# A change to a kernel

A Trainium2 kernel in raw Bass. Each change is traced through the code before it is run; then its result is given, and at the end why.

## The inputs

The reference program's inputs, by name, type and shape:

~~~text
x: float32 [100000, 32]
src: int32 [50000]
dst: int32 [50000]
edge_attr_16: float32 [50000, 16]
edge_weight: float32 [50000]
L1_gnn_w: float32 [4, 32, 32]
L1_gnn_fc_w: float32 [1, 64]
L1_gnn_fc_b: float32 [1]
L1_gnn_bias: float32 [32]
L2_gnn_W1: float32 [80, 56]
L2_gnn_b1: float32 [56]
L2_gnn_W2: float32 [56, 32]
L2_gnn_b2: float32 [32]
~~~

## The kernel

This version passes the check below. Parts that the changes do not touch are left out, as marked.

~~~python
from contextlib import ExitStack
import numpy as np
import concourse.bass as bass
from concourse import mybir
ALU = mybir.AluOpType
ACT = mybir.ActivationFunctionType
AX = mybir.AxisListType
F32 = mybir.dt.float32
F16 = mybir.dt.float16
I32 = mybir.dt.int32
P = 128
N = 100000
E = 50000
F = 32
H = 4
A = 16
MID = 56
C = 14
T = 392
CHUNKS = T // C
TURNS = CHUNKS // 2
EP = P * T
ROWS = 784
NP = P * ROWS
NC = ROWS // CHUNKS
# ... lines 26 to 28 left out
RW = 36
WS, WD = 3, 2 + A
M2 = 64
CAT = 2 * F + A + 1
BIG = 1.5e38
SKIP = 200000.0
assert T % (2 * C) == 0 and EP >= E and NP >= N and PADKEY >= N and (2 * C) % 4 == 0
def build_gnn(nc, x, src, dst, attr, ew, w, fc_w, fc_b, bias, W1, b1, W2, b2, out):
# ... lines 37 to 43 left out
    with ExitStack() as ctx:
        def sb(name, shape, dt=F32):
            return ctx.enter_context(nc.sbuf_tensor(name, shape, dt))
        def sem(name):
            return ctx.enter_context(nc.semaphore(name))
# ... lines 49 to 51 left out
        before = sb("before", [P, P], F16)
# ... lines 53 to 56 left out
        onesT = sb("onesT", [P, T])
# ... lines 58 to 63 left out
        X = sb("X", [P, T, F])
        SEG = sb("SEG", [P, T + 1, F])
# ... lines 66 to 74 left out
        mark, inner_row = high, key_i
        ew_sb = sb("ew_sb", [P, T])
        keyf = sb("keyf", [P, T])
        same = [sb(f"same{k}", [P, T]) for k in range(2)]
        whole = [sb(f"whole{k}", [P, T]) for k in range(2)]
# ... lines 80 to 84 left out
        dst_row = [sb(f"dst_row{k}", [P, T], I32) for k in range(2)]
        out_row = [sb(f"out_row{k}", [P, T], I32) for k in range(2)]
        a_src = sb("a_src", [P, H, T])
        a_dst = sb("a_dst", [P, H, T])
        seg_flat = SEG[:, :, :].rearrange("p t f -> p (t f)")
        back, own_score = (seg_flat[:, q * H * T:(q + 1) * H * T].rearrange("p (h t) -> p h t", h=H)
                           for q in range(2))
        fore = seg_flat[:, 2 * H * T:2 * H * T + H * (T + 1)].rearrange("p (h t) -> p h t", h=H)
        onehot = [sb(f"onehot{i}", [P, T], F16) for i in range(4)]
        half_i = sb("half_i", [P, 2], I32)
# ... lines 95 to 107 stand in the diff
        int_c = sb("int_c", [P, 2, C], I32)
# ... lines 109 to 116 stand in the diff
        std = sb("std", [P, 3 * C])
        cen = sb("cen", [P, NC, F])
        cen_flat = cen[:, :, :].rearrange("p c f -> p (c f)")
        sqr = sb("sqr", [P, NC, F])
        both = sb("both", [P, 2 * C, F])
        ha, hb = both[:, 0:C, :], both[:, C:2 * C, :]
        a_dst_flat = a_dst[:, :, :].rearrange("p h t -> p (h t)")
# ... lines 124 to 130 stand in the diff
        prod = node_in_all[:, :, :].rearrange("p b n -> p (b n)")[:, 0:C * H * F]\
            .rearrange("p (c h f) -> p c h f", h=H, f=F)
        node_out = [sb(f"node_out{b}", [P, NC, F]) for b in range(2)]
# ... lines 134 to 137 left out
        dst_prev = sb("dst_prev", [P, 1], I32)
        dst_next = sb("dst_next", [P, 1], I32)
        disorder = sb("disorder", [P, 1])
        unsorted = sb("unsorted", [1, 1], I32)
        fix = sb("fix", [P, RW])
        fix_c = sb("fix_c", [P, RW])
        fix_row = sb("fix_row", [P, 1], I32)
        fix_h = sb("fix_h", [P, 1, F])
# ... lines 146 to 151 stand in the diff
        endsT = sb("endsT", [F, 2, P])
        carryT = sb("carryT", [F, P + 1])
        carryT_back = sb("carryT_back", [F, P])
        carry = sb("carry", [P, F])
        carry_back = sb("carry_back", [P, F])
        hist_ps = ctx.enter_context(nc.psum_tensor("hist_ps", [P, 512], F32))
        count_ps = [ctx.enter_context(nc.psum_tensor(f"count_ps{b}", [P, 512], F32)) for b in range(2)]
        turn_ps = [ctx.enter_context(nc.psum_tensor(f"turn_ps{b}", [P, 512], F32)) for b in range(2)]
        y_ps = ctx.enter_context(nc.psum_tensor("y_ps", [P, 512], F32))
        hid_ps = ctx.enter_context(nc.psum_tensor("hid_ps", [P, 512], F32))
        y_banks = [y_ps, hid_ps]
        turn_banks = [turn_ps[0], turn_ps[1], count_ps[0], count_ps[1]]
        hid_banks = [hid_ps, hist_ps]
        carry_ps = ctx.enter_context(nc.psum_tensor("carry_ps", [P, 512], F32))
        turns = {e: sem(f"turns_{e}") for e in ("dve", "act", "pool", "sp", "pe")}
        dve_chain = sem("dve_chain")
# ... lines 168 to 178 left out
        disorder_ready, disorder_sum, unsorted_ready = sem("disorder_ready"), sem("disorder_sum"), sem("unsorted_ready")
        sorted_used, edges_loaded = sem("sorted_used"), sem("edges_loaded")
        q_used, q_last, fix_ready, fix_written = sem("q_used"), sem("q_last"), sem("fix_ready"), sem("fix_written")
# ... lines 182 to 187 left out
        gathers = {n: sems(f"gather_{n}_") for n in ("l0", "l1", "l2", "l3")}
        scatters = {n: sems(f"scatter_{n}_") for n in ("l0", "l1", "l2", "l3")}
# ... lines 190 to 198 left out
        turned, copied = sem("turned"), sem("copied")
        attr_loaded, attr_used = sems("attr_loaded"), sems("attr_used")
        cat_ready, cat_used, hid_ready, hid_copied = sem("cat_ready"), sem("cat_used"), sem("hid_ready"), sem("hid_copied")
        x2_ready, x2_copied = sem("x2_ready"), sem("x2_copied")
        node_loaded, node_used, node_ready, node_stored = (
            sems("node_loaded"), sems("node_used"), sems("node_ready"), sems("node_stored"))
# ... lines 205 to 209 left out
        def take(eng, s, n=1):
            eng.wait_ge(s, n)
            eng.sem_inc(s, -n)
# ... lines 213 to 215 left out
        def dst_unsorted(eng):
            eng.wait_ge(unsorted_ready, 1)
            return eng.value_load(unsorted[0:1, 0:1], min_val=0, max_val=1) != 0
        block = ctx.enter_context(nc.Block())
        GROUPS = [(0, 4), (4, 8), (8, 12), (12, 14)]
        @block.gpsimd
        def _(pool):
            nc.gpsimd.iota(digits_row[:, :], [[1, T]], base=0, channel_multiplier=0,
                           allow_small_or_imprecise_dtypes=True)
            nc.gpsimd.iota(half_i[:, :], [[0, 2]], base=0, channel_multiplier=1)
            nc.gpsimd.memset(ident[:, :], 0.0)
            nc.gpsimd.memset(before[:, :], 1.0)
            nc.gpsimd.memset(rest[:, :], 1.0)
            nc.gpsimd.memset(ones16[:, :], 1.0)
# ... lines 230 to 237 stand in the diff
                                    base=0, pattern=[[-1, P]], channel_multiplier=1).then_inc(consts_iota, 1)
            nc.gpsimd.affine_select(out=before[:, :], in_=before[:, :], compare_op=ALU.is_ge, fill=0.0,
                                    base=-1, pattern=[[1, P]], channel_multiplier=-1).then_inc(consts_iota, 1)
            nc.gpsimd.affine_select(out=rest[:, :], in_=rest[:, :], compare_op=ALU.is_ge, fill=0.0,
                                    base=0, pattern=[[-1, P]], channel_multiplier=1).then_inc(consts_iota, 1)
            nc.gpsimd.affine_select(out=first_row[:, :], in_=first_row[:, :], compare_op=ALU.is_ge, fill=0.0,
                                    base=0, pattern=[[0, P]], channel_multiplier=-1).then_inc(consts_iota, 1)
# ... lines 245 to 247 left out
            def gather(b, way, table, width, s):
                for j in range(C):
                    pool.indirect_dma_start(
                        got[b][:, (way * C + j) * width:(way * C + j + 1) * width], None, table,
                        bass.IndirectOffsetOnAxis(ap=row_c[b][:, way, j:j + 1], axis=0),
                        bounds_check=N - 1, oob_is_err=False).then_inc(s, 16)
            def scatter(b, table, data, width, s, bound):
                for j in range(C):
                    pool.indirect_dma_start(
                        table, bass.IndirectOffsetOnAxis(ap=row_c[b][:, 2, j:j + 1], axis=0),
                        data[:, j * width:(j + 1) * width], None,
                        bounds_check=bound, oob_is_err=False).then_inc(s, 16)
            def sort(k, W):
                for n in range(2):
                    with pool.Fori(0, TURNS) as i:
                        for b in range(2):
                            take(pool, rows_ready[b])
                            take(pool, pay_ready[b])
                            scatter(b, (mid_table, edge_table)[n][k],
                                    put[b][:, :], W,
                                    sort_scatter[2 * k + n][b], EP - 1)
                    for b in range(2):
                        pool.wait_ge(sort_scatter[2 * k + n][b], PRIME + 16 * C * TURNS)
                    pool.sem_inc(pass_written, 1)
# ... lines 272 to 274 left out
            for layer, (table, width, ways, target, wide) in enumerate((
# ... lines 276 to 282 left out
                def scatter_chunk(b):
                    take(pool, put_ready[b])
                    scatter(b, target, put[b][:, :], wide, scatters[name][b], N - 1)
                if layer in (0, 3):
# ... lines 287 to 289 left out
                    with pool.Fori(0, TURNS - 1) as i:
# ... lines 291 to 295 left out
                else:
                    with pool.Fori(0, TURNS) as i:
                        for b in range(2):
                            gather_chunk(b)
                    if layer == 2:
                        pool.wait_ge(nodes_done, 1)
# ... lines 302 to 313 stand in the diff
        @block.sync
        def _(sp):
            sp.dma_start(key_i[:, :], src.rearrange("(p t) -> p t", t=T)).then_inc(edges_in, 16)
            sp.dma_start(ew_sb[:, :], ew.rearrange("(p t) -> p t", t=T)).then_inc(edges_in, 16)
            sp.dma_start(dst_row[1][:, :], dst.rearrange("(p t) -> p t", t=T)).then_inc(edges_in, 16)
            sp.dma_start(src_row[1][:, :], src.rearrange("(p t) -> p t", t=T)).then_inc(edges_in, 16)
            sp.wait_ge(staging_set, 1)
            sp.dma_start(dst_prev[1:P, :], dst.rearrange("(p t) -> p t", t=T)[0:P - 1, T - 1:T],
                         allow_slow_non_contiguous=True).then_inc(edges_in, 16)
            sp.dma_start(dst_next[0:P - 1, :], dst.rearrange("(p t) -> p t", t=T)[1:P, 0:1],
# ... lines 324 to 329 left out
            for q in (0, M2):
                sp.dma_start(W1_sb[0:CAT - 1, q:q + MID], W1).then_inc(consts_load, 16)
                sp.dma_start(W1_sb[CAT - 1:CAT, q:q + MID], b1.rearrange("(a n) -> a n", a=1)).then_inc(consts_load, 16)
                sp.dma_start(W2_sb[q:q + MID, :], W2).then_inc(consts_load, 16)
            sp.dma_start(W2_sb[MID:MID + 1, :], b2.rearrange("(a n) -> a n", a=1)).then_inc(consts_load, 16)
# ... lines 335 to 340 left out
            with sp.Fori(0, TURNS) as i:
                for b in range(2):
                    c = i * 2 + b
                    take(sp, init_out[b], 32)
                    sp.dma_start(node_out[b][:, :, :], xv[:, bass.ts(c, NC), :]).then_inc(init_in[b], 16)
                    take(sp, init_padded[b])
                    sp.dma_start(x1v[:, bass.ts(c, NC), :], node_out[b][:, :, :]).then_inc(init_out[b], 16)
                    sp.dma_start(x2v[:, bass.ts(c, NC), :], node_in[b][:, :, :]).then_inc(init_out[b], 16)
# ... lines 349 to 380 left out
            with sp.Fori(0, TURNS) as i:
                for b in range(2):
                    take(sp, h1_ready[b])
                    sp.dma_start(h1v[:, i * 2 + b, :], put[b][:, 0:C * F]).then_inc(h1_stored[b], 16)
# ... lines 385 to 393 left out
            with sp.Fori(0, TURNS) as i:
                for b in range(2):
                    c = i * 2 + b
                    take(sp, attr_used[b])
                    sp.dma_start(attr_c[b][:, :, :], av[:, bass.ts(c, C), :]).then_inc(attr_loaded[b], 16)
                    take(sp, node_used[b])
                    sp.dma_start(node_in[b][:, :, :], x2v[:, bass.ts(c, NC), :]).then_inc(node_loaded[b], 16)
            sp.wait_ge(layer_done, 4)
        @block.scalar
        def _(act):
            act.wait_ge(staging_set, 2)
            act.wait_ge(consts_iota, 5)
            def sort(k, W):
                for n in range(2):
                    take(act, pay_made)
                    with act.Fori(0, TURNS) as i:
                        for b in range(2):
                            landed(act, "act", sort_scatter[2 * k + n][b], i * (16 * C) + PRIME)
                            pc = put[b][:, 0:C * W].rearrange("p (c w) -> p c w", w=W)
                            nc.scalar.activation(pc, PAY[k][:, bass.ts(i * 2 + b, C), :], ACT.Copy).then_inc(pay_ready[b], 1)
                            if k == 0 and n == 0:
                                take(act, init_in[b], 16)
                                nc.scalar.activation(node_in[b][:, :, 0:F], node_out[b][:, :, :], ACT.Copy)\
                                    .then_inc(init_padded[b], 1)
            sort(0, WS)
            with act.If(dst_unsorted(act)):
                act.wait_ge(attr_in, 16)
                act.wait_ge(sorted_used, 1)
                nc.scalar.activation(PAY[1][:, :, 2:WD], scan_in.rearrange("p (t a) -> p t a", a=A),
                                     ACT.Copy).then_inc(attr_copied, 1)
                sort(1, WD)
            def root(n, m=1):
                for _ in range(m):
                    take(act, var_ready)
                    nc.scalar.activation(std[:, 0:n], var[:, 0:n], ACT.Sqrt).then_inc(std_ready, 1)
            with act.Fori(0, TURNS) as i:
                for b in range(2):
                    root(2 * C)
                    root(C)
            root(1)
            with act.Fori(0, TURNS) as i:
                root(C, 2)
# ... lines 436 to 439 left out
            with act.Fori(0, TURNS) as i:
                for b in range(2):
                    for g, (j0, j1) in enumerate(GROUPS):
                        take(act, turned)
# ... lines 444 to 446 left out
                        nc.scalar.activation(qT[g % 2][:, 0:(j1 - j0) * P], turn_ps[g % 2][:, 0:(j1 - j0) * P],
                                             ACT.Copy).then_inc(copied, 1)
# ... lines 449 to 489 stand in the diff
            with act.Fori(0, TURNS) as i:
                root(C, 2)
        @block.tensor
        def _(pe):
            pe.wait_ge(consts_iota, 5)
            pe.wait_ge(consts_dve, 1)
            def turn_ends(ways=1):
                take(pe, ends_ready)
                nc.tensor.transpose(carry_ps[0:F, 0:P], ends[:, 0, :], ident[:, :])
                nc.tensor.transpose(carry_ps[0:F, P:2 * P], ends[:, 1, :], ident[:, :]).then_inc(ends_turned, 1)
                take(pe, carry_ready)
                for q in range(ways):
# ... lines 502 to 511 stand in the diff
                        for q in range(0, T, 8):
                            t = nc.tensor.matmul(carry_ps[:, 0:P], hot16[0][:, q:q + 8, :].rearrange("p t a -> p (t a)"),
# ... lines 514 to 519 stand in the diff
                    take(pe, base_ready)
                    if n == 0:
                        nc.tensor.matmul(hist_ps[:, 0:HIGH], ones16[:, :], high_hot[1][:, 0:HIGH], start=True,
                                         stop=True).then_inc(high_free, 2)
                    for q in range(2):
                        nc.tensor.matmul(count_ps[q][:, 0:R], first_row[:, :], base[:, 0:R], start=True, stop=True,
                                         skip_group_check=True)
                    with pe.Fori(0, TURNS) as i:
                        for j in range(2 * C):
                            pe.wait_ge(rank_hot, j + 1)
                            nc.tensor.matmul(count_ps[j % 2][:, 0:R], before[:, :], onehot[j % 4][:, 0:R],
                                             start=False, stop=True, skip_group_check=True).then_inc(rank_ready, 1)
                            pe.wait_ge(rank_read, j + 1)
                            nc.tensor.matmul(count_ps[1 - j % 2][:, 0:R], rest[:, :], onehot[(j - 1) % 4][:, 0:R],
                                             start=False, stop=True, skip_group_check=True).then_inc(rank_free, 1)
                            nc.tensor.matmul(count_ps[1 - j % 2][:, 0:R], ones16[:, :], onehot[j % 4][:, 0:R],
                                             start=False, stop=True, skip_group_check=True).then_inc(rank_done, 1)
                            if n == 0:
                                pe.wait_ge(high_hot_ready, j + 1)
                                nc.tensor.matmul(hist_ps[:, 0:HIGH], ones16[:, :], high_hot[j % 2][:, 0:HIGH],
                                                 start=False, stop=True, skip_group_check=True).then_inc(high_free, 1)
                        if n == 0:
# ... lines 542 to 550 stand in the diff
            turn_ends(2)
            turn_ends(2)
            turn_ends(2)
            pe.wait_ge(consts_load, 16 * 11)
            with pe.Fori(0, TURNS) as i:
                for b in range(2):
                    take(pe, q_ready)
                    def turn(g):
                        j0, j1 = GROUPS[g]
# ... lines 560 to 562 left out
                        t.then_inc(turned, 1)
                    turn(0)
                    take(pe, y_used)
                    for g, (j0, j1) in enumerate(GROUPS):
                        if g < 3:
                            turn(g + 1)
                        pe.wait_ge(copied, g + 1)
# ... lines 570 to 573 left out
                    pe.sem_inc(copied, -4)
            turn_ends()
            with pe.Fori(0, TURNS) as i:
                for b in range(2):
                    take(pe, cat_ready)
                    for g, (j0, j1) in enumerate(GROUPS):
# ... lines 580 to 582 left out
                        t.then_inc(turned, 1)
                    def hidden(g):
                        n = (GROUPS[g][1] - GROUPS[g][0]) * P
                        pe.wait_ge(copied, g + 1)
                        nc.tensor.matmul(hid_banks[g % 2][:, 0:n], W1_sb[:, :], catT[g % 2][:, 0:n], start=True,
                                         stop=True, skip_group_check=True).then_inc(hid_ready, 1)
                    hidden(0)
                    take(pe, y_used)
                    for g, (j0, j1) in enumerate(GROUPS):
                        if g < 3:
                            hidden(g + 1)
                        pe.wait_ge(hid_copied, g + 1)
# ... lines 595 to 598 left out
                    pe.sem_inc(copied, -4)
                    pe.sem_inc(hid_copied, -4)
# ... lines 601 to 603 left out
        def _(dve):
            v = nc.vector
            chain = [0]
            def link(ins):
                chain[0] += 1
                ins.then_inc(dve_chain, 1)
                dve.wait_ge(dve_chain, chain[0])
            def chain_end():
                if chain[0]:
                    dve.sem_inc(dve_chain, -chain[0])
                chain[0] = 0
            def per_row(a, n, f=F):
                return a.unsqueeze(2).to_broadcast([P, n, f])
            def per_feature(a, n, f=F):
                return a.unsqueeze(1).to_broadcast([P, n, f])
# ... lines 619 to 625 left out
            def scale(n):
                link(v.tensor_tensor(cen[:, 0:n, :], cen[:, 0:n, :], per_row(std[:, 0:n], n), ALU.mult))
            def layernorm_relu(src_ap, dst_ap, n):
                center(src_ap, n)
                root(n)
                scale(n)
                link(v.tensor_scalar(dst_ap, cen[:, 0:n, :], 0.0, None, ALU.max))
            def root(n):
                dve.sem_inc(var_ready, 1)
                take(dve, std_ready)
                link(v.reciprocal(std[:, 0:n], std[:, 0:n]))
            link(v.memset(dst_prev[:, :], -1))
            link(v.memset(dst_next[:, :], -1))
# ... lines 639 to 641 left out
            link(v.memset(edge_prev[0][:, :], -1.0))
            link(v.memset(edge_next[0][:, :], -1.0))
            dve.sem_inc(staging_set, 1)
            link(v.memset(onesT[:, :], 1.0))
            link(v.memset(fix[:, :], 0.0))
# ... lines 647 to 649 left out
            link(v.tensor_scalar(half_i[:, 1:2], half_i[:, 1:2], 15, None, ALU.bitwise_and))
            link(v.tensor_copy(half_f[:, :], half_i[:, :]))
            link(v.tensor_scalar(block_mask[:, :], digits_row[:, 0:8], half_f[:, 0:1], None, ALU.is_equal))
# ... lines 653 to 669 stand in the diff
                link(v.tensor_copy(ends[:, 0, 0:f], values))
                v.tensor_copy(ends[:, 1, 0:f], factors.to_broadcast([P, f])).then_inc(dve_chain, 1)
# ... lines 672 to 682 left out
                link(v.tensor_copy(endsT[:, :, :], carry_ps[0:F, 0:2 * P].rearrange("f (a p) -> f a p", a=2)))
                if op == ALU.max:
                    link(v.tensor_scalar(endsT[:, 1, :], endsT[:, 1, :], -1.0, BIG, ALU.add, ALU.mult))
# ... lines 686 to 695 left out
                if back:
                    v.tensor_copy(carry_back[:, :], carry_ps[:, 256 + F:256 + 2 * F]).then_inc(dve_chain, 1)
                    chain[0] += 1
                link(v.tensor_copy(carry[:, :], carry_ps[:, 256:256 + F]))
            def first_places(R, q_hist):
# ... lines 701 to 706 stand in the diff
                        dve.sem_inc(pay_made, 1)
                        whole_i = out_row[k]
# ... lines 709 to 714 left out
                        for q, (half, half_int) in enumerate(((junk, whole_i), (hist_sb, key_i))):
                            link(v.tensor_copy(half[:, :], half_int[:, :]))
# ... lines 717 to 729 stand in the diff
                    else:
                        take(dve, high_free, 2)
# ... lines 732 to 741 left out
                    chain_end()
                    with dve.Fori(0, TURNS) as i:
                        for b in range(2):
                            link(v.tensor_scalar(digit_c[:, :], digit[:, bass.ts(i * 2 + b, C)], 1.0, None, ALU.mult))
# ... lines 746 to 836 left out
            def passed(name, b, i, ways):
                landed(dve, "dve", gathers[name][b], (i + 1) * (16 * C * ways))
# ... lines 839 to 849 left out
            def gather_loop(name, sides, body, after=None):
                chain_end()
                with dve.Fori(0, TURNS - 1) as i:
# ... lines 853 to 858 left out
                    chain_end()
                for b in range(2):
                    passed(name, b, TURNS - 1, len(sides))
                    body(b, TURNS - 1)
                    if after:
                        after(b, TURNS - 1)
                chain_end()
            def find_fixes(k):
                link(v.tensor_tensor(mark[:, :], last[k][:, :], whole[k][:, :], ALU.mult))
                link(v.tensor_copy(junk[:, :], out_row[k][:, :]))
                link(v.tensor_tensor(hist_sb[:, :], junk[:, :], mark[:, :], ALU.mult))
                link(v.tensor_reduce(sums[:, 0:1], hist_sb[:, :], AX.X, ALU.add))
                link(v.tensor_reduce(sums[:, 1:2], mark[:, :], AX.X, ALU.add))
                link(v.tensor_scalar(sums[:, 1:2], sums[:, 1:2], -SKIP, SKIP, ALU.mult, ALU.add))
                link(v.tensor_tensor(sums[:, 0:1], sums[:, 0:1], sums[:, 1:2], ALU.add))
                link(v.tensor_copy(fix_row[:, :], sums[:, 0:1]))
# ... lines 875 to 880 stand in the diff
                link(v.tensor_copy(row_c[b][:, 2, :], inner_row[:, bass.ts(c, C)]))
# ... lines 882 to 891 stand in the diff
                c = i * 2 + b
                layernorm_relu(rows_of(b, 0, 2), both[:, :, :], 2 * C)
                link(v.tensor_tensor(X[:, bass.ts(c, C), :], rows_of(b, 1), per_row(onesT[:, 0:C], C), ALU.mult))
                link(v.tensor_tensor(ha[:, :, :], ha[:, :, :], hb[:, :, :], ALU.subtract))
                link(v.tensor_tensor(ha[:, :, :], ha[:, :, :], per_row(ew_sb[:, bass.ts(c, C)], C), ALU.mult))
                scan_chunk(c, ha, same[0][:, bass.ts(c, C)], ALU.mult, ALU.add)
            l0_sides = [(0, dst_row[0]), (1, src_row[0])]
# ... lines 899 to 901 left out
            find_fixes(0)
            dve.wait_ge(consts_load, 16 * 11)
            for h in range(H):
                dve.sem_inc(w_used, 1)
                take(dve, w_loaded, 16)
                for side in range(2):
                    link(v.tensor_tensor(w_prod, w_head, per_feature(fcw_sb[:, side * F:(side + 1) * F], F), ALU.mult))
# ... lines 909 to 924 left out
            dve.sem_inc(fix_ready, 1)
# ... lines 926 to 958 left out
            def l1_gathered(b, i):
                c = i * 2 + b
                rows = put[b][:, 0:C * F].rearrange("p (c w) -> p c w", w=F)
# ... lines 962 to 1032 left out
            with dve.Fori(0, TURNS - 1) as i:
# ... lines 1034 to 1037 left out
                chain_end()
            for b in range(2):
                take(dve, q_used)
                if b == 0:
                    weigh(1, CHUNKS - 1)
                l1_put(b, CHUNKS - 2 + b, TURNS - 1)
            take(dve, y_used)
            carries(ALU.add, SEG[:, T, :], whole[0][:, T - 1:T], F)
            link(v.tensor_tensor(fix[:, 0:F], fix[:, 0:F], carry[:, :], ALU.add))
            link(v.tensor_tensor(fix[:, 0:F], fix[:, 0:F], carry_l0[:, :], ALU.add))
            dve.sem_inc(fix_ready, 1)
            chain_end()
            neutral_column(-BIG)
            dve.wait_ge(layer_done, 2)
            l2_sides = [(0, src_row[1]), (1, dst_row[1])]
            first_rows(l2_sides)
            for b in range(2):
# ... lines 1055 to 1064 stand in the diff
                link(v.tensor_tensor(both[:, :, :], rows[:, :, 0:F], per_feature(bias_sb[:, :], 2 * C), ALU.add))
                dve.sem_inc(x2_ready, 1)
                center(both[:, :, :], 2 * C)
                link(v.tensor_scalar(var[:, 2 * C:3 * C], rows[:, 0:C, F], 1.0, None, ALU.max))
                root(3 * C)
                link(v.tensor_scalar(more[:, bass.ts(c, C)], std[:, 2 * C:3 * C], 1.0, None, ALU.mult))
                scale(2 * C)
                take(dve, cat_used)
                for side in range(2):
                    link(v.tensor_scalar(cat[:, :, side * F:(side + 1) * F], cen[:, side * C:(side + 1) * C, :],
                                         0.0, None, ALU.max))
                take(dve, attr_loaded[b], 16)
                link(v.tensor_copy(cat[:, :, 2 * F:2 * F + A], attr_c[b][:, :, :]))
                dve.sem_inc(attr_used[b], 1)
                dve.sem_inc(cat_ready, 1)
                take(dve, x2_copied)
            def l2_maxima(c):
                take(dve, y_ready)
                scan_chunk(c, y_ps[:, 0:C * F].rearrange("p (c w) -> p c w", w=F), digit[:, bass.ts(c, C)],
                           ALU.add, ALU.max)
                dve.sem_inc(y_used, 1)
            def l2_nodes(b):
                take(dve, node_loaded[b], 16)
                take(dve, node_stored[b], 32)
                link(v.tensor_tensor(node_out[b][:, :, :], node_in[b][:, :, 0:F], per_feature(bias_sb[:, :], NC), ALU.add))
                dve.sem_inc(node_used[b], 1)
                center(node_out[b][:, :, :], NC)
                root(NC)
                scale(NC)
                link(v.scalar_tensor_tensor(out=node_out[b][:, :, :], in0=cen[:, 0:NC, :], scalar=0.0,
                                            in1=node_out[b][:, :, :], op0=ALU.max, op1=ALU.add))
                dve.sem_inc(node_ready[b], 1)
            l2_nodes(0)
            passed("l2", 0, 0, 2)
            l2_edges(0, 0)
            give_rows(0, 2, l2_sides)
            chain_end()
            with dve.Fori(0, TURNS - 2) as i:
                for b in (1, 0):
                    c = i * 2 + (1 if b else 2)
                    l2_nodes(b)
                    passed("l2", b, i if b else i + 1, 2)
                    l2_edges(b, c)
# ... lines 1108 to 1114 stand in the diff
                if c + 2 < CHUNKS:
# ... lines 1116 to 1161 stand in the diff
                link(v.tensor_tensor(ha, ha, per_row(more[:, bass.ts(c, C)], C), ALU.mult))
                scan_chunk(c, ha, same[1][:, bass.ts(c, C)], ALU.mult, ALU.add)
            def l3_put(b, i):
                def rows_made(c, rows):
                    link(v.tensor_tensor(ha, SEG[:, bass.ds(c * C + 1, C), :], per_row(deg[1][:, bass.ts(c, C)], C),
                                         ALU.mult))
                    link(v.tensor_tensor(rows, ha, X[:, bass.ts(c, C), :], ALU.add))
                put_inner("l3", b, i, F, rows_made)
            gather_loop("l3", [(0, src_row[1])], l3_gathered, l3_put)
            carries(ALU.add, SEG[:, T, :], whole[1][:, T - 1:T], F)
            link(v.scalar_tensor_tensor(out=fix[:, 0:F], in0=carry[:, :], scalar=fix_std[:, 0:1], in1=fix[:, 0:F],
                                        op0=ALU.mult, op1=ALU.add))
            dve.sem_inc(fix_ready, 1)
# ... lines 1175 to 1199 left out
~~~

## The check

Each version is built for the chip and then run in the instruction-level simulator with its race detector on. The run must end, and the outputs must be finite and agree with the reference within bounds. A version can fail by a data race, a semaphore race, a deadlock, NaN or inf, wrong values, a read of memory that it has not written, or a refusal by the build. The simulator fills memory that was never written with NaN and refuses most reads of bytes that still belong to an earlier tile.

## Change 1, to the kernel above

~~~diff
--- before.py
+++ after.py
@@ -95,13 +95,13 @@
         half_f = sb("half_f", [P, 2])
         block_mask = sb("block_mask", [P, 8])
         place_mask = sb("place_mask", [P, 16])
-        pairs = sb("pairs", [P, 8, 16])
         pair_sums = sb("pair_sums", [P, 16])
         spread16 = sb("spread16", [P, 16, 16])
         high_hot = [sb(f"high_hot{i}", [P, HIGH + 1], F16) for i in range(2)]
         digit_c = sb("digit_c", [P, C])
         high_c = sb("high_c", [P, C])
         base = sb("base", [P, T])
+        pairs = base[:, 0:P].rearrange("p (k b) -> p k b", b=16)
         hist_sb = sb("hist_sb", [P, T])
         junk = sb("junk", [P, T])
         rank_c = sb("rank_c", [P, C])
@@ -109,8 +109,8 @@
         flt_c = sb("flt_c", [P, 2, C])
         row_c = [sb(f"row_c{b}", [P, 3, C], I32) for b in range(2)]
         got = [sb(f"got{b}", [P, 2 * C * RW]) for b in range(2)]
-        put_all = [sb(f"put{b}", [P, 4 * P]) for b in range(2)]
-        put = [a[:, 0:C * RW] for a in put_all]
+        put = [sb(f"put{b}", [P, C * RW]) for b in range(2)]
+        hidT = [sb(f"hidT{b}", [P, 4 * P]) for b in range(2)]
         attr_c = [sb(f"attr_c{b}", [P, C, A]) for b in range(2)]
         sums = sb("sums", [P, NC])
         var = sb("var", [P, 3 * C])
@@ -124,7 +124,6 @@
         a_src_flat = a_src[:, :, :].rearrange("p h t -> p (h t)")
         cat = a_dst_flat[:, 0:C * CAT].rearrange("p (c k) -> p c k", k=CAT)
         catT = [a_src_flat[0:CAT, q * 4 * P:(q + 1) * 4 * P] for q in range(2)]
-        hidT = [a[0:2 * M2, :] for a in put_all]
         qT = [a_src_flat[:, q * 4 * P:(q + 1) * 4 * P] for q in range(2)]
         node_in_all = sb("node_in", [P, 2, NC * RW])
         node_in = [node_in_all[:, b, :].rearrange("p (r w) -> p r w", w=RW) for b in range(2)]
@@ -146,6 +145,9 @@
         fix_score = sb("fix_score", [P, H, 1])
         fix_std = sb("fix_std", [P, 1])
         carry_l0 = sb("carry_l0", [P, F])
+        fix_x2 = sb("fix_x2", [P, F])
+        fix_max = sb("fix_max", [P, F])
+        gain_l2 = sb("gain_l2", [P, F])
         edge_prev = [sb(f"edge_prev{k}", [P, 1]) for k in range(2)]
         edge_next = [sb(f"edge_next{k}", [P, 1]) for k in range(2)]
         ends = sb("ends", [P, 2, F])
@@ -230,8 +232,9 @@
             nc.gpsimd.memset(first_row[:, :], 1.0)
             for b in range(2):
                 nc.gpsimd.memset(got[b][:, :], 0.0)
-                nc.gpsimd.memset(put_all[b][:, :], 0.0)
+                nc.gpsimd.memset(put[b][:, :], 0.0)
                 nc.gpsimd.memset(node_in[b][:, :, :], 0.0)
+                nc.gpsimd.memset(hidT[b][:, :], 1.0)
             pool.drain().then_inc(consts_iota, 1)
             pool.wait_ge(consts_iota, 1)
             nc.gpsimd.affine_select(out=ident[:, :], in_=ident[:, :], compare_op=ALU.not_equal, fill=1.0,
@@ -302,12 +305,11 @@
                     with pool.Fori(0, TURNS) as i:
                         for b in range(2):
                             scatter_chunk(b)
-                if layer != 2:
-                    take(pool, fix_ready)
-                    pool.indirect_dma_start(target, bass.IndirectOffsetOnAxis(ap=fix_row[:, 0:1], axis=0),
-                                            fix[:, 0:wide], None, bounds_check=N - 1, oob_is_err=False)\
-                        .then_inc(fix_written, 16)
-                    pool.wait_ge(fix_written, 16 * {0: 1, 1: 2, 3: 3}[layer])
+                take(pool, fix_ready)
+                pool.indirect_dma_start(target, bass.IndirectOffsetOnAxis(ap=fix_row[:, 0:1], axis=0),
+                                        fix[:, 0:wide], None, bounds_check=N - 1, oob_is_err=False)\
+                    .then_inc(fix_written, 16)
+                pool.wait_ge(fix_written, 16 * (layer + 1))
                 for b in range(2):
                     pool.wait_ge(scatters[name][b], PRIME + 16 * C * TURNS)
                 pool.sem_inc(layer_done, 1)
@@ -449,41 +451,49 @@
             x3v = x3_table.rearrange("(p r) f -> p r f", p=P)
             ov = out.rearrange("(p r) f -> p r f", p=P)
             act.sem_inc(cat_used, 1)
-            with act.Fori(0, TURNS) as i:
-                for b in range(2):
-                    c = i * 2 + b
-                    root(NC)
-                    take(act, node_ready[b])
-                    act.dma_start(x3v[:, bass.ts(c, NC), :], node_out[b][:, :, :]).then_inc(node_stored[b], 16)
-                    act.dma_start(ov[:, bass.ts(c, NC), :], node_out[b][:, :, :]).then_inc(node_stored[b], 16)
-                    take(act, x2_ready)
-                    nc.scalar.activation(X[:, bass.ts(c, C), :], hb, ACT.Copy).then_inc(x2_copied, 1)
-                    root(3 * C)
-                    def copy_cat(g):
-                        n = (GROUPS[g][1] - GROUPS[g][0]) * P
-                        pe_bank = turn_banks[g]
-                        act.wait_ge(turned, g + 1)
-                        nc.scalar.activation(catT[g % 2][:, 0:n], pe_bank[0:CAT, 0:n], ACT.Copy).then_inc(copied, 1)
-                    def copy_hid(g):
-                        n = (GROUPS[g][1] - GROUPS[g][0]) * P
-                        act.wait_ge(hid_ready, g + 1)
-                        nc.scalar.activation(hidT[g % 2][0:MID, 0:n], hid_banks[g % 2][0:MID, 0:n], ACT.Relu, scale=0.99)
-                        nc.scalar.activation(hidT[g % 2][M2:M2 + MID, 0:n], hid_banks[g % 2][M2:M2 + MID, 0:n],
-                                             ACT.Copy, scale=0.01).then_inc(hid_copied, 1)
-                    copy_cat(0)
-                    copy_cat(1)
-                    for g in range(4):
-                        copy_hid(g)
-                        if g < 2:
-                            copy_cat(g + 2)
-                        if g == 1:
-                            act.sem_inc(cat_used, 1)
-                    act.sem_inc(turned, -4)
-                    act.sem_inc(hid_ready, -4)
+            def l2_nodes(b, c):
+                root(NC)
+                take(act, node_ready[b])
+                act.dma_start(x3v[:, bass.ts(c, NC), :], node_out[b][:, :, :]).then_inc(node_stored[b], 16)
+                act.dma_start(ov[:, bass.ts(c, NC), :], node_out[b][:, :, :]).then_inc(node_stored[b], 16)
+            def copy_cat(g):
+                n = (GROUPS[g][1] - GROUPS[g][0]) * P
+                act.wait_ge(turned, g + 1)
+                nc.scalar.activation(catT[g % 2][:, 0:n], turn_banks[g][0:CAT, 0:n], ACT.Copy).then_inc(copied, 1)
+            def copy_hid(g):
+                n = (GROUPS[g][1] - GROUPS[g][0]) * P
+                act.wait_ge(hid_ready, g + 1)
+                nc.scalar.activation(hidT[g % 2][0:MID, 0:n], hid_banks[g % 2][0:MID, 0:n], ACT.Relu, scale=0.99)
+                nc.scalar.activation(hidT[g % 2][M2:M2 + MID, 0:n], hid_banks[g % 2][M2:M2 + MID, 0:n],
+                                     ACT.Copy, scale=0.01).then_inc(hid_copied, 1)
+            def l2_edges(c):
+                take(act, x2_ready)
+                nc.scalar.activation(X[:, bass.ts(c, C), :], hb, ACT.Copy).then_inc(x2_copied, 1)
+                root(3 * C)
+                copy_cat(0)
+                copy_cat(1)
+                for g in range(4):
+                    copy_hid(g)
+                    if g < 2:
+                        copy_cat(g + 2)
+                    if g == 1:
+                        act.sem_inc(cat_used, 1)
+                act.sem_inc(turned, -4)
+                act.sem_inc(hid_ready, -4)
+            with act.Fori(0, TURNS - 1) as i:
+                for b in range(2):
+                    l2_nodes(b, i * 2 + b)
+                    l2_edges(i * 2 + b)
+            l2_nodes(0, CHUNKS - 2)
+            l2_edges(CHUNKS - 2)
+            l2_nodes(1, CHUNKS - 1)
+            root(C)
             for b in range(2):
                 take(act, node_stored[b], 32)
             act.sem_inc(nodes_done, 1)
-            with act.Fori(0, TURNS) as i:
+            root(C)
+            l2_edges(CHUNKS - 1)
+            with act.Fori(1, TURNS) as i:
                 root(C, 2)
             take(act, deg_ready)
             nc.scalar.activation(deg[1][:, :], deg[1][:, :], ACT.Sqrt).then_inc(deg_rooted, 1)
@@ -502,10 +512,7 @@
                     t = nc.tensor.transpose(carry_ps[:, 256 + q * F:256 + (q + 1) * F], (carryT, carryT_back)[q][:, 0:P],
                                             ident[0:F, 0:F])
                 t.then_inc(carry_turned, 1)
-            take(pe, disorder_ready)
-            nc.tensor.matmul(carry_ps[0:1, 0:1], disorder[:, :], onesT[:, 0:1], start=True, stop=True)\
-                .then_inc(disorder_sum, 1)
-            def sort():
+            def sort(k):
                 for n, R in enumerate((LOW, HIGH)):
                     if n == 0:
                         take(pe, hot16_ready)
@@ -514,6 +521,10 @@
                                                  hot16[1][:, q:q + 8, :].rearrange("p t a -> p (t a)"),
                                                  start=(q == 0), stop=(q == T - 8))
                         t.then_inc(pairs_ready, 1)
+                        if k == 0:
+                            take(pe, disorder_ready)
+                            nc.tensor.matmul(carry_ps[0:1, P:P + 1], disorder[:, :], onesT[:, 0:1], start=True,
+                                             stop=True).then_inc(disorder_sum, 1)
                         take(pe, spread_ready)
                         nc.tensor.matmul(hist_ps[:, 0:R], onesT[:, 0:P], spread16[:, :, :].rearrange("p a b -> p (a b)"),
                                          start=True, stop=True).then_inc(hist_ready, 1)
@@ -542,9 +553,9 @@
                             pe.sem_inc(high_hot_ready, -2 * C)
                         pe.sem_inc(rank_hot, -2 * C)
                         pe.sem_inc(rank_read, -2 * C)
-            sort()
+            sort(0)
             with pe.If(dst_unsorted(pe)):
-                sort()
+                sort(1)
             turn_ends()
             turn_ends()
             turn_ends()
@@ -653,17 +664,6 @@
             link(v.tensor_scalar(place_mask[:, :], digits_row[:, 0:16], half_f[:, 1:2], None, ALU.is_equal))
             dve.sem_inc(consts_dve, 1)
             dve.wait_ge(edges_in, 96)
-            link(v.tensor_copy(keyf[:, :], dst_row[1][:, :]))
-            link(v.tensor_copy(edge_prev[1][:, :], dst_prev[:, :]))
-            link(v.tensor_copy(edge_next[1][:, :], dst_next[:, :]))
-            link(v.tensor_tensor(junk[:, 0:1], keyf[:, 0:1], edge_prev[1][:, :], ALU.is_lt))
-            link(v.tensor_tensor(junk[:, 1:T], keyf[:, 1:T], keyf[:, 0:T - 1], ALU.is_lt))
-            link(v.tensor_reduce(disorder[:, :], junk[:, :], AX.X, ALU.add))
-            dve.sem_inc(disorder_ready, 1)
-            take(dve, disorder_sum)
-            link(v.tensor_scalar(junk[0:1, 0:1], carry_ps[0:1, 0:1], 1.0, None, ALU.min))
-            link(v.tensor_copy(unsorted[:, :], junk[0:1, 0:1]))
-            dve.sem_inc(unsorted_ready, 1)
             chain_end()
             def carries(op, values, factors, f, back=None):
                 neutral = 0.0 if op == ALU.add else -BIG
@@ -701,6 +701,19 @@
                 link(v.tensor_copy(hist_sb[:, 0:R], q_hist[:, 0:R]))
                 link(v.tensor_tensor_scan(base[:, 0:R], onesT[:, 0:R], hist_sb[:, 0:R], 0.0, ALU.mult, ALU.add))
                 link(v.tensor_tensor(base[:, 0:R], base[:, 0:R], hist_sb[:, 0:R], ALU.subtract))
+            def count_disorder():
+                link(v.tensor_copy(keyf[:, :], dst_row[1][:, :]))
+                link(v.tensor_copy(edge_prev[1][:, :], dst_prev[:, :]))
+                link(v.tensor_copy(edge_next[1][:, :], dst_next[:, :]))
+                link(v.tensor_tensor(junk[:, 0:1], keyf[:, 0:1], edge_prev[1][:, :], ALU.is_lt))
+                link(v.tensor_tensor(junk[:, 1:T], keyf[:, 1:T], keyf[:, 0:T - 1], ALU.is_lt))
+                link(v.tensor_reduce(disorder[:, :], junk[:, :], AX.X, ALU.add))
+                dve.sem_inc(disorder_ready, 1)
+            def decide_order():
+                take(dve, disorder_sum)
+                link(v.tensor_scalar(junk[0:1, 0:1], carry_ps[0:1, P:P + 1], 1.0, None, ALU.min))
+                link(v.tensor_copy(unsorted[:, :], junk[0:1, 0:1]))
+                dve.sem_inc(unsorted_ready, 1)
             def sort(k):
                 for n, R in enumerate((LOW, HIGH)):
                     if n == 0:
@@ -717,13 +730,17 @@
                             link(v.tensor_tensor(hot16[q], per_row(half[:, :], T, 16),
                                                  per_feature(digits_row[:, 0:16], T, 16), ALU.is_equal))
                         dve.sem_inc(hot16_ready, 1)
+                        if k == 0:
+                            count_disorder()
                         take(dve, pairs_ready)
-                        link(v.tensor_tensor(pairs[:, :, :], carry_ps[:, 0:P].rearrange("p (k b) -> p k b", b=16),
+                        link(v.tensor_tensor(pairs, carry_ps[:, 0:P].rearrange("p (k b) -> p k b", b=16),
                                              per_row(block_mask[:, :], 8, 16), ALU.mult))
-                        link(v.tensor_reduce(pair_sums[:, :], pairs[:, :, :].rearrange("p k b -> p b k"), AX.X, ALU.add))
+                        link(v.tensor_reduce(pair_sums[:, :], pairs.rearrange("p k b -> p b k"), AX.X, ALU.add))
                         link(v.tensor_tensor(spread16[:, :, :], per_row(place_mask[:, :], 16, 16),
                                              per_feature(pair_sums[:, :], 16, 16), ALU.mult))
                         dve.sem_inc(spread_ready, 1)
+                        if k == 0:
+                            decide_order()
                         take(dve, hist_ready)
                         first_places(R, hist_ps)
                         link(v.memset(high_hot[1][:, :], 0.0))
@@ -875,6 +892,11 @@
                 link(v.scalar_tensor_tensor(out=junk[:, :], in0=whole[k][:, :], scalar=SKIP, in1=junk[:, :],
                                             op0=ALU.mult, op1=ALU.add))
                 link(v.tensor_copy(inner_row[:, :], junk[:, :]))
+            def keep_marked(kept, rows, c, width=F):
+                marked = cen_flat[:, 0:C * width].rearrange("p (c w) -> p c w", w=width)
+                link(v.tensor_tensor(marked, rows, per_row(mark[:, bass.ts(c, C)], C, width), ALU.mult))
+                link(v.tensor_reduce(fix_c[:, 0:width], marked.rearrange("p c w -> p w c"), AX.X, ALU.add))
+                link(v.tensor_tensor(kept[:, 0:width], kept[:, 0:width], fix_c[:, 0:width], ALU.add))
             def put_inner(name, b, i, width, rows_made):
                 c = i * 2 + b
                 landed(dve, "dve", scatters[name][b], i * (16 * C) + PRIME)
@@ -882,10 +904,7 @@
                 rows = put[b][:, 0:C * width].rearrange("p (c w) -> p c w", w=width)
                 rows_made(c, rows)
                 dve.sem_inc(put_ready[b], 1)
-                marked = cen_flat[:, 0:C * width].rearrange("p (c w) -> p c w", w=width)
-                link(v.tensor_tensor(marked, rows, per_row(mark[:, bass.ts(c, C)], C, width), ALU.mult))
-                link(v.tensor_reduce(fix_c[:, 0:width], marked.rearrange("p c w -> p w c"), AX.X, ALU.add))
-                link(v.tensor_tensor(fix[:, 0:width], fix[:, 0:width], fix_c[:, 0:width], ALU.add))
+                keep_marked(fix, rows, c, width)
             def neutral_column(value):
                 link(v.memset(SEG[:, 0, :], value))
             def l0_gathered(b, i):
@@ -1055,10 +1074,11 @@
                 dve.sem_inc(attr_used[b], 1)
                 dve.sem_inc(node_stored[b], 32)
                 dve.sem_inc(node_used[b], 1)
-                link(v.memset(put_all[b][:, :], 1.0))
             link(v.memset(cat, 1.0))
             link(v.tensor_scalar(digit[:, :], same[1][:, :], -1.0, BIG, ALU.add, ALU.mult))
-            link(v.tensor_scalar(base[:, :], whole[1][:, :], -1.0, BIG, ALU.add, ALU.mult))
+            find_fixes(1)
+            link(v.memset(fix_x2[:, :], 0.0))
+            link(v.memset(fix_max[:, :], 0.0))
             chain_end()
             def l2_edges(b, c):
                 rows = rows_of(b, 0, 2, RW)
@@ -1108,7 +1128,7 @@
                     give_rows(b, c + 2, l2_sides)
                     l2_maxima(c - 1)
                 chain_end()
-            for c in range(CHUNKS - 3, CHUNKS):
+            for c in range(CHUNKS - 3, CHUNKS - 1):
                 l2_nodes(c % 2)
                 passed("l2", c % 2, c // 2, 2)
                 l2_edges(c % 2, c)
@@ -1116,46 +1136,54 @@
                     give_rows(c % 2, c + 2, l2_sides)
                 l2_maxima(c - 1)
                 chain_end()
-            def l2_own(c):
-                columns = slice(c * C, (c + 1) * C) if isinstance(c, int) else bass.ts(c, C)
-                layernorm_relu(X[:, columns, :], hb, C)
             def l2_put(b, c, i):
                 landed(dve, "dve", scatters["l2"][b], i * (16 * C) + PRIME)
-                link(v.tensor_copy(row_c[b][:, 2, :], out_row[1][:, bass.ts(c, C)]))
+                link(v.tensor_copy(row_c[b][:, 2, :], inner_row[:, bass.ts(c, C)]))
                 rows = put[b][:, 0:C * F].rearrange("p (c w) -> p c w", w=F)
-                link(v.tensor_tensor(rows, per_row(base[:, bass.ts(c, C)], C), per_feature(carry[:, :], C), ALU.add))
-                link(v.tensor_tensor(rows, rows, SEG[:, bass.ds(c * C + 1, C), :], ALU.max))
-                link(v.scalar_tensor_tensor(out=rows, in0=rows, scalar=0.01, in1=rows, op0=ALU.mult, op1=ALU.max))
-                link(v.tensor_tensor(rows, rows, hb, ALU.max))
-                link(v.tensor_tensor(rows, rows, X[:, bass.ts(c, C), :], ALU.add))
+                x2 = X[:, bass.ts(c, C), :]
+                layernorm_relu(x2, hb, C)
+                best = SEG[:, bass.ds(c * C + 1, C), :]
+                link(v.scalar_tensor_tensor(out=ha, in0=best, scalar=0.01, in1=best, op0=ALU.mult, op1=ALU.max))
+                link(v.tensor_tensor(ha, ha, hb, ALU.max))
+                link(v.tensor_tensor(rows, ha, x2, ALU.add))
                 dve.sem_inc(put_ready[b], 1)
-                link(v.tensor_scalar(X[:, bass.ts(c, C), :], rows, 1.0, None, ALU.mult))
-            l2_own(0)
+                keep_marked(fix_x2, x2, c)
+                keep_marked(fix_max, ha, c)
+                link(v.tensor_scalar(x2, rows, 1.0, None, ALU.mult))
+            l2_nodes(1)
+            for c in range(2):
+                l2_put(c, c, 0)
+            chain_end()
+            passed("l2", 1, TURNS - 1, 2)
+            l2_edges(1, CHUNKS - 1)
+            l2_maxima(CHUNKS - 2)
+            l2_put(0, 2, 1)
             l2_maxima(CHUNKS - 1)
             take(dve, y_used)
+            l2_put(1, 3, 1)
+            chain_end()
+            with dve.Fori(2, TURNS) as i:
+                for b in range(2):
+                    l2_put(b, i * 2 + b, i)
+                chain_end()
             carries(ALU.max, SEG[:, T, :], whole[1][:, T - 1:T], F)
-            chain_end()
-            with dve.Fori(0, TURNS - 1) as i:
-                for b in range(2):
-                    c = i * 2 + b
-                    l2_put(b, c, i)
-                    l2_own(c + 1)
-                chain_end()
-            l2_put(0, CHUNKS - 2, TURNS - 1)
-            l2_own(CHUNKS - 1)
-            l2_put(1, CHUNKS - 1, TURNS - 1)
+            link(v.scalar_tensor_tensor(out=gain_l2[:, :], in0=carry[:, :], scalar=0.01, in1=carry[:, :],
+                                        op0=ALU.mult, op1=ALU.max))
+            link(v.tensor_tensor(gain_l2[:, :], gain_l2[:, :], fix_max[:, :], ALU.max))
+            link(v.tensor_tensor(fix[:, 0:F], fix_x2[:, :], gain_l2[:, :], ALU.add))
+            dve.sem_inc(fix_ready, 1)
+            link(v.tensor_tensor(gain_l2[:, :], gain_l2[:, :], fix_max[:, :], ALU.subtract))
             chain_end()
             neutral_column(0.0)
             link(v.tensor_scalar(deg[1][:, :], deg[1][:, :], 1.0, None, ALU.max))
             dve.sem_inc(deg_ready, 1)
             take(dve, deg_rooted)
             link(v.reciprocal(deg[1][:, :], deg[1][:, :]))
-            find_fixes(1)
             link(v.tensor_tensor(junk[:, :], deg[1][:, :], mark[:, :], ALU.mult))
             link(v.tensor_reduce(fix_std[:, :], junk[:, :], AX.X, ALU.add))
-            link(v.memset(fix[:, :], 0.0))
             dve.wait_ge(layer_done, 3)
             first_rows([(0, src_row[1])])
+            link(v.tensor_copy(fix[:, 0:F], gain_l2[:, :]))
             def l3_gathered(b, i):
                 c = i * 2 + b
                 layernorm_relu(rows_of(b), ha, C)
~~~

### Trace

1. The hunks in order.
 - `pairs` becomes a view of `base[:, 0:P]`.
 - `put` shrinks from 512 to 504 columns, and `hidT` gets two own [128, 512] tensors, set to 1.0 by Pool.
 - `fix_x2`, `fix_max` and `gain_l2` are new.
 - Pool now does a fix scatter in every layer, with `fix_written` waited at 16, 32, 48, 64.
 - The scalar l2 loop is cut into helpers with a hand-made tail around `nodes_done`.
 - The PE disorder matmul moves into `sort(0)`, to `carry_ps[0:1, P:P + 1]`; the DVE halves become `count_disorder` and `decide_order`.
 - `find_fixes(1)` moves before l2, and `keep_marked` is split out.
 - `l2_put` uses `inner_row`, starts before the last edge chunk, and `carries(ALU.max…)` moves behind all puts. `fix` is seeded from `gain_l2` for l3.

2. `pairs` on `base`. The view is 128 columns of 392. DVE writes it, reduces it to `pair_sums` under `link`, and only later writes `base` in `first_places`. In a second sort, PE's earlier `base` reads precede the rank matmuls whose signals DVE has used. The alias is ordered.

3. `hidT` and `put`. C*RW = 504 holds every `put` use (14*36, 14*32, and in the sorts 14*3 and 14*18). `hidT` is set before `pool.drain().then_inc(consts_iota, 1)`, and both the scalar engine and PE wait for `consts_iota` 5. The engine then writes rows 0:56 and 64:120, so row 56 stays 1.0 for the b2 row. Growth is 4096 - 64 - 512 + 384 = 3904 bytes per partition. The total cannot be formed, since many allocations are left out.

4. Scalar against DVE in the l2 tail. DVE order is nodes and edges up to chunk 26, `l2_nodes(1)`, puts 0 and 1, `l2_edges(1, 27)`, `l2_maxima(26)`, put 2, `l2_maxima(27)`, put 3, then puts 4..27. Scalar order is `l2_nodes(1, 27)`, `root(C)`, the `node_stored` takes, `nodes_done`, `root(C)`, `l2_edges(27)`, then `Fori(1, TURNS)` with two roots. Roots for puts number 2 + 13*2 = 28, which equals CHUNKS. PE's chunk 27 takes `y_used`, which `l2_maxima(26)` gives before put 2 asks for a root. No cycle is seen here.

5. Pool in layer 2. Put 2 waits for 16*C on scatter slot 0. Pool reaches that scatter after all gathers and `nodes_done`. Rows for chunk 27 were given at c = 25, and `nodes_done` depends only on the node DMAs, issued before put 1's root. `row_c[b][:, 2, :]` does not overlap the ways 0 and 1 that a gather reads. This closes.

6. `both` as scratch in early puts. Could the scalar copy of `hb` for chunk 26 still be running? `l2_edges` ends in `take(dve, x2_copied)`, fed by that activation, so no. `cen`, `var` and `std` are DVE-side and linked or signalled.

7. Values. Before, an edge with `whole` = 1 got max(SEG, carry), then the leaky step, then max with `hb`. Now such rows are skipped and one row is written with `fix_x2 + max(leaky(carry), fix_max)`. The leaky step is monotone, so both agree. For l3, X at the mark lacks the carry gain, and `fix` starts at gain minus `fix_max`, which adds it back. `fix` is overwritten only after `dve.wait_ge(layer_done, 3)`, which Pool gives after `fix_written` 48. `fix_row` is rewritten after `layer_done` 2, past the layer 1 fix scatter. `find_fixes(1)` now writes `mark`, `inner_row`, `junk` and `hist_sb` earlier; the printed l2 lines do not write `mark` or `inner_row` afterwards.

8. The moved disorder count overwrites `keyf` and `junk`. DVE has completed both `hot16` products from `junk` through `link`, so `junk` is free. Whether the left-out part of `sort` needs an older `keyf` cannot be seen, so nothing is concluded.

9. The disorder matmul's place in PSUM. PE does:
 - 49 matmuls into `carry_ps[:, 0:P]`, the last with `t.then_inc(pairs_ready, 1)`;
 - `take(pe, disorder_ready)`;
 - a matmul into `carry_ps[0:1, P:P + 1]`, then `disorder_sum`.

 DVE does:
 - `dve.sem_inc(hot16_ready, 1)`, then `count_disorder()`, ending in `disorder_ready`;
 - `take(dve, pairs_ready)`;
 - the `pairs` multiply, reading `carry_ps[:, 0:P]`.

 The bytes differ: columns 0..127 against column 128. But `carry_ps` is [P, 512] fp32, one 2 KiB bank. The write is in quadrant 0, and the read covers all four quadrants.

10. Does anything hold one behind the other? `disorder_ready` is raised before DVE takes `pairs_ready`, hence before the read. It shows PE only that counting is over. `pairs_ready` releases DVE at the end of PE's last pair matmul, and PE then needs nothing later from DVE. `take(dve, disorder_sum)` stands behind `spread_ready`, after the read, and `take(pe, spread_ready)` stands behind the disorder matmul. So PE's write and DVE's read are released by nearly the same event with no edge between them. If counting finishes late, PE is released by `disorder_ready` while DVE goes straight to the read, with the same result.

11. What such a pair costs. The Trainium skill's page "PSUM — Partial Sum Buffer" says a TensorE write and a VectorE read in one bank and quadrant at once raise `PSUM_COLLISION`, even at disjoint columns, and that guarding must be by bank and quadrant. Its start flag clears only written bits, and the pair sum is complete, so accumulation itself is not damaged. The old code had this matmul alone in the bank, with DVE waiting on `disorder_sum` before anything else used `carry_ps`. That protection went with the moved block.

12. The result's read. `carry_ps[0:1, P:P + 1]` is read in `decide_order` after `disorder_sum`, while PE then writes `hist_ps`, another bank. Later `carry_ps` writes come behind further DVE signals. Only the pair in step 9 is open.

13. Weighing. The l2 rearrangement counts out and its values agree. The open fault is the unordered PE write and DVE read in the `carry_ps` bank in `sort(0)`, met early in the run on every schedule as an unordered pair. The forecast is a data race reported as a PSUM bank conflict; the remaining doubt is whether the detector judges by bank or by bytes.

Verdict before the run: it fails with a data race (chance of passing: 25 in 100).

### Result

The version failed with a data race.

~~~text
PsumBankConflict: PSUM bank conflict (core 0): DVE READ(carry_ps) and the earlier PE WRITE(carry_ps) both use PSUM bank 7, partitions 0-31, and nothing orders them: the earlier instruction is PE instruction #50 and engine DVE is only synchronized with PE instructions through #49.
Prior Instruction I-2676 :  PE Matmult out=[dt.float32@carry_ps_set+128:[[512, 1], [1, 1]]] in=[dt.float32@onesT_set:[[392, 128], [1, 1]], dt.float32@disorder_set:[[1, 128], [1, 1]]] start_tensor_calc=True stop_tensor_calc=True tile_size=(128, 32) tile_position=(0, 0)  update:S[disorder_sum]++1
Current Instruction I-3802 : DVE TensorTensor out=[dt.float32@base_set:[[392, 128], [1, 128]]] in=[dt.float32@carry_ps_set:[[512, 128], [1, 128]], dt.float32@block_mask_set:[[8, 128], [1, 8], [0, 16]]] op=AluOpType.mult  update:S[dve_chain]++1
~~~

## Trying a fix

Steps 9 and 10 found it. PE instruction #50 is the matmul writing `carry_ps` column 128; I-3802 is the `pairs` multiply in bank 7. `pairs_ready` covers PE only through #49. Taking `disorder_sum` before that read supplies the missing order.

~~~diff
--- before.py
+++ after.py
@@ -711,5 +711,4 @@
                 dve.sem_inc(disorder_ready, 1)
             def decide_order():
-                take(dve, disorder_sum)
                 link(v.tensor_scalar(junk[0:1, 0:1], carry_ps[0:1, P:P + 1], 1.0, None, ALU.min))
                 link(v.tensor_copy(unsorted[:, :], junk[0:1, 0:1]))
@@ -733,4 +732,5 @@
                         if k == 0:
                             count_disorder()
+                            take(dve, disorder_sum)
                         take(dve, pairs_ready)
                         link(v.tensor_tensor(pairs, carry_ps[:, 0:P].rearrange("p (k b) -> p k b", b=16),
~~~

With `disorder_sum` taken before the multiply, DVE is synchronized through PE #50, and the later read in `decide_order` is covered too. No cycle arises: PE needs only `hot16_ready` and `disorder_ready` for that matmul, both raised earlier. The semaphore still has one increment and one take, and no space is added. The remaining risk is a fault hidden so far, in left-out uses of `keyf` or in the rearranged layer 2. Chance of passing: 84 in 100.

The patched version passed the check.

The run confirms that `disorder_sum`, taken before the `pairs` multiply, closes the fault; the patched version was not run on a chip. It is a cure: write and read are now ordered. It gives up letting that read start before the disorder matmul ends. Putting PE's matmul behind `take(pe, spread_ready)`, with DVE's take of `disorder_sum` back in `decide_order`, would also order them; with the take left before the multiply the two engines would wait for each other. "PE needs only" is too narrow: PE also waits for `consts_iota` and `consts_dve` first.

## Why change 1 failed

The deciding rule, that different engines must be ordered per bank and quadrant rather than per byte, comes from the Trainium skill's page "PSUM — Partial Sum Buffer". Before the change, DVE did `take(dve, disorder_sum)` before any later use of `carry_ps`. A run on a chip would be harmed where the two overlap: the page gives `PSUM_COLLISION` and mostly wrong read data. Change 1 was not run on a chip.

The trace in hindsight. Steps 9 to 11 decided it.

Step 8 is false in "both `hot16` products from `junk`": one half is in `junk`, the other in `hist_sb`. `junk` is still free, since the products are linked.

Step 5 is false in "Put 2 waits for 16*C": the threshold is `i * (16 * C) + PRIME`, so 16*C + PRIME. Its "depends only on the node DMAs" is too narrow: the scalar engine also passes put 0's `root(C)` before it raises `nodes_done`.

Step 6 is false in calling `std` "DVE-side": the scalar engine writes it in `root`. The order still holds, through `var_ready` and `std_ready`.

Step 13's doubt, bank or bytes, is settled: the detector judges by bank and partitions. The patched version's pass supports the l2 rearrangement in steps 4 to 7. Steps 3 and 8 met left-out lines and said so.

To carry over. When an access to PSUM is moved, check it against every access that another engine makes to the same bank and 32-partition quadrant, reads included: the end of one must be ordered before the start of the other, as by a semaphore that the first raises and the second waits for. Separate columns do not help.
